# A change to a kernel

A Trainium2 kernel in raw Bass. Each change is traced through the code before it is run; then its result is given, and at the end why.

## The inputs

From the reference program:

~~~python
kernel_name = 'mk_recurrent_d1_jaxref_r8_ce7b84'
~~~

The reference program's inputs, by name, type and shape:

~~~text
L0_attn_x: float32 [8, 512, 128]
L0_attn_A: float32 [64, 64]
L0_attn_dt_A: float32 []
L0_attn_B_w: float32 [64, 128]
L0_attn_B_b: float32 [64]
L0_attn_C_w: float32 [64, 128]
L0_attn_C_b: float32 [64]
L0_attn_D_w: float32 [128, 64]
L0_attn_D_b: float32 [128]
L0_attn_conv_w: float32 [128, 1, 3]
L0_attn_conv_b: float32 [128]
L0_attn_gate_w: float32 [256, 128]
L0_attn_gate_b: float32 [256]
L0_attn_ln_in_g: float32 [128]
L0_attn_ln_in_b: float32 [128]
L0_attn_ln_st_g: float32 [64]
L0_attn_ln_st_b: float32 [64]
L0_ffn_ln_gamma: float32 [128]
L0_ffn_ln_beta: float32 [128]
L0_ffn_abel_w: float32 [128, 128]
L0_ffn_abel_b: float32 [128]
L0_ffn_moe_gate_w: float32 [128, 8]
L0_ffn_moe_gate_b: float32 [8]
L0_ffn_ew1: float32 [8, 128, 256]
L0_ffn_eb1: float32 [8, 256]
L0_ffn_ew2: float32 [8, 256, 128]
L0_ffn_eb2: float32 [8, 128]
L0_ffn_gens: float32 [3, 128, 128]
L0_ffn_gc_w: float32 [256, 1]
L0_ffn_gc_b: float32 [1]
~~~

## The kernel

This version passes the check below. Parts that the changes do not touch are left out, as marked.

~~~python
from contextlib import ExitStack
import concourse.bass as bass
from concourse import mybir
ALU = mybir.AluOpType
ACT = mybir.ActivationFunctionType
AX_X = mybir.AxisListType.X
F32 = mybir.dt.float32
BF16 = mybir.dt.bfloat16
I32 = mybir.dt.int32
P = 128
EPS = 1e-5
SCALE_STEPS = 5
TAYLOR = 10
UNROLL = 8
ROWS = 128
HALVES = 2
SEG = 16
ROUNDS = 5
RECORDS = 5
OUT_PLACES = 5
FIRST_STEP = 12
# ... lines 22 to 32 left out
def build(nc, I, out):
    NB, T, H = I["L0_attn_x"].shape
    S = I["L0_attn_A"].shape[0]
    E, _, F = I["L0_ffn_ew1"].shape
    NROT = I["L0_ffn_gens"].shape[0]
    K = F // P
    SUB = T // P
    NS = NB * SUB
    L = T // SEG
    W = P + 1
    RECORD = F + K * W + K + (W + 1) // 2
    Q = NS // HALVES
    HALF_TILES = Q * P * 2 // ROWS + E - 1
    HALF_ROWS = HALF_TILES * ROWS
    TILES = HALVES * HALF_TILES
    RW = P + 1
    JUNK = HALF_ROWS + 1
    CHUNK = 3
# ... lines 51 to 53 left out
    with ExitStack() as ctx:
        sems = {}
        def sem(name):
            if name not in sems:
                sems[name] = ctx.enter_context(nc.semaphore(name))
            return sems[name]
        def sb(name, shape, dt=F32):
            return ctx.enter_context(nc.sbuf_tensor(name, shape, dt))
        banks = [ctx.enter_context(nc.psum_tensor(f"bank{i}", [P, 512], F32)) for i in range(8)]
        ident = sb("ident", [P, P])
# ... lines 64 to 67 left out
        earlier = sb("earlier", [P, P])
# ... lines 69 to 124 left out
        experts = sb("experts", [P, E, RECORD])
# ... lines 126 to 147 left out
        Wst = late[:, 0:L * S].rearrange("p (k n) -> p k n", n=S)
        csT = late[:, L * S:2 * L * S].rearrange("p (k n) -> p k n", n=P)
        CT = xaT[:, :, 0:2 * P].rearrange("p b (m n) -> p b m n", n=P)
        Rho = sb("Rho", [P, L + 1])
        staged = sb("staged", [P, SUB, P])
        pulls = sb("pulls", [P, 4, SUB, 2, W])
# ... lines 154 to 161 left out
        hidden = desk[:, 12 * P:16 * P].rearrange("p (a k r) -> p a k r", a=2, k=K)
# ... lines 163 to 169 left out
        values = [buf(0), buf(1), buf(6), buf(4)]
        silus = [buf(2), buf(3)]
        abel_now = buf(5)
        gains = sb("gains", [P, 2, 7, SUB])
        weights = sb("weights", [P, NS, 2])
        dot_h = sb("dot_h", [P, NS])
        record = sb("record", [P, RECORDS, RECORD])
# ... lines 177 to 190 left out
        tile_at = sb("tile_at", [P, HALVES, HALF_TILES])
        slot_at = sb("slot_at", [P, HALVES, HALF_TILES])
        tile_i = sb("tile_i", [P, HALVES, HALF_TILES], I32)
        past = records[:, 0:TILES * (E - 1)].rearrange("p (h t e) -> p h t e", h=HALVES, e=E - 1)
        beyond = records[:, 3 * NS * E:3 * NS * E + TILES * E].rearrange("p (h t e) -> p h t e", h=HALVES, e=E)
        expert_f = sb("expert_f", [P, HALVES, HALF_TILES])
        expert_of = sb("expert_of", [P, TILES], I32)
        row_shift = sb("row_shift", [P, 2, HALVES, HALF_TILES])
        row_shift_i = sb("row_shift_i", [P, TILES], I32)
        token_rows_i = sb("token_rows_i", [P, TILES], I32)
        top = sb("top", [P, 6, NS])
        m1, m2, r_1, r_2, tw, margin = (top[:, i, :] for i in range(6))
        w1, w2 = weights[:, :, 0], weights[:, :, 1]
# ... lines 204 to 209 left out
        def front_sync(sp):
# ... lines 211 to 247 left out
            load(experts[:, :, 0:F], I["L0_ffn_ew1"].rearrange("e d f -> d e f"), "ew1_loaded")
            sp.wait_ge(sem("zero_ready"), 1)
            for h in range(HALVES):
# ... lines 251 to 256 left out
            sp.dma_start(experts[0:3, :, F + K * W + K:], eb2_parts.rearrange("e a w -> a e w")).then_inc(sem("eb2_stored"), 16)
        def front_gpsimd(pool):
# ... lines 259 to 263 left out
            def ones_where(out, base, compare):
                table(pool.memset(out, 0.0))
                return pool.affine_select(out=out, in_=out, compare_op=compare, fill=1.0, base=base, pattern=[[-1, P]], channel_multiplier=1)
            ones_where(ident[:, :], 0, ALU.not_equal).then_inc(sem("ident_ready"), 1)
            pool.memset(ones[:, :], 1.0).then_inc(sem("ones_ready"), 1)
            pool.wait_ge(sem("ident_ready"), 1)
            pool.tensor_copy(ident_gc[:, 0:P], ident[:, :])
# ... lines 271 to 282 left out
            table(pool.iota(iota_i[:, :], pattern=[[0, NS], [-1, E]], base=E, channel_multiplier=0))
            pool.tensor_copy(rank[:, :, :], iota_i[:, :].rearrange("p (s e) -> p s e", s=NS))
            pool.memset(experts[:, :, F + K * W + K:], 0.0)
# ... lines 286 to 291 left out
            table(pool.iota(tile_i[:, :, :], pattern=[[0, HALVES], [1, HALF_TILES]], base=0, channel_multiplier=0))
            table(pool.tensor_copy(tile_at[:, :, :], tile_i[:, :, :]))
            table(pool.iota(tile_i[:, :, :], pattern=[[0, HALVES], [P, HALF_TILES]], base=0, channel_multiplier=1))
            pool.tensor_copy(slot_at[:, :, :], tile_i[:, :, :])
            table(pool.iota(iota_i[:, 0:NS], pattern=[[0, HALVES], [2 * T, NB // HALVES], [2, SUB]], base=JUNK, channel_multiplier=2 * SUB))
# ... lines 297 to 303 left out
            def own(i, shape):
                return ident[0:3, i:i + 1].unsqueeze(2).broadcast_to([3] + shape)
# ... lines 306 to 334 left out
        def front_tensor(pe):
            def z_transposes(n):
# ... lines 337 to 339 left out
                for s in range(SUB):
                    t = pe.transpose(banks[7 * (n % 2)][:, s * P:(s + 1) * P], z_rows[:, n * SUB + s, :], ident[:, :])
                t.then_inc(sem("zT"), 1)
            def ew2_transposes(q):
                if q == 0:
                    pe.wait_ge(sem("ew2_loaded"), 16)
                for i in range(4):
                    t = pe.transpose(banks[3 + q][:, i * P:(i + 1) * P], ew2[:, 2 * q + i // K, i % K, :], ident[:, :])
# ... lines 348 to 361 left out
            def B_product(i):
# ... lines 363 to 365 left out
                elif i == 0:
# ... lines 367 to 387 left out
            for m in range(NROT):
                pe.transpose(banks[1][:, m * P:(m + 1) * P], gens[:, m, :], ident[:, :])
            pe.transpose(banks[1][0:S, 384:384 + S], A_in, ident[0:S, 0:S])
            pe.matmul(banks[2][0:S, 0:1], ones[0:1, 0:S], dt_row, start=True, stop=True).then_inc(sem("expm_in"), 1)
            for k in range(TAYLOR - 1, 0, -1):
# ... lines 393 to 396 left out
                if k == 8:
                    pe.wait_ge(sem("matrices_loaded"), 80)
                    for j in range(2):
                        pe.transpose(banks[0][:, j * P:(j + 1) * P], gate_w[:, j, :], ident[:, :])
                    for j in range(2):
                        pe.transpose(banks[0][:, 2 * P + j * S:2 * P + (j + 1) * S], BC_w[:, j, :], ident[0:S, 0:S])
                    pe.transpose(banks[0][:, 384:512], D_w[:, :, :].rearrange("p j n -> p (j n)"), ident[:, :]).then_inc(sem("small_T"), 1)
                if 4 <= k <= 7:
                    ew2_transposes(7 - k)
                if k == 3:
                    pe.wait_ge(sem("weights_loaded"), 16 * N_W)
                    pe.transpose(banks[7][:, 464:464 + E], eb2[:, :], ident[0:E, 0:E])
                    pe.transpose(banks[7][:, 480:480 + E * K], eb1_rows[:, :], ident[0:E * K, 0:E * K])
# ... lines 410 to 413 left out
            for m in range(4):
                t = pe.transpose(banks[2][:, m * P:(m + 1) * P], EX[:, m, :], ident[:, :])
# ... lines 416 to 419 left out
            for k in range(SCALE_STEPS):
# ... lines 421 to 432 left out
                elif k == 3:
# ... lines 434 to 438 left out
                elif k >= 2:
# ... lines 440 to 476 left out
            pe.matmul(banks[6][:, 256:256 + 2 * HALVES * E], earlier[:, :], places[:, :, :, Q - 1:NS:Q], start=True, stop=True)
            pe.matmul(banks[6][:, 288:288 + 2 * HALVES * E], ones[:, :], places[:, :, :, Q - 1:NS:Q], start=True, stop=True).then_inc(sem("count_sums"), 1)
# ... lines 479 to 485 left out
        def front_scalar(act):
# ... lines 487 to 493 left out
            def affine(n):
                act.wait_ge(sem("zT"), n + 1)
                z = banks[7 * (n % 2)][:, :]
                act.activation(xpad[:, n * SUB + 1:(n + 1) * SUB + 1, :], z.rearrange("p (k n) -> p k n", k=SUB), ACT.Identity,
                               bias=col["ln_in_b"], scale=col["ln_in_g"]).then_inc(sem("affine"), 1)
                act.activation(xT[:, n, :], z, ACT.Identity, bias=col["ln_beta"], scale=col["ln_gamma"]).then_inc(sem("zT_used"), 1)
            def conv_centre(i):
                n = conv_order[i]
                act.wait_ge(sem("affine"), n + 1)
                act.activation(conv_tile(n), xpad[:, n * SUB + 1:(n + 1) * SUB + 1, :], ACT.Identity, bias=col["conv_b"], scale=conv_w1)\
                   .then_inc(sem("conv_centre"), 1)
            def gate(i):
                act.wait_ge(sem("gate_in"), i + 1)
                act.activation(gi[:, conv_order[i], :], banks[3 + i % 2][:, :], ACT.Tanh, scale=0.5, bias=half_gate_b).then_inc(sem("gate_read"), 1)
            def rotated_copy(e):
                act.wait_ge(sem("ew2_rotated"), e + 1)
                act.copy(experts[:, e, F:F + K * W], banks[1 + e % 2][:, 0:K * W]).then_inc(sem("ew2r_ready"), 1)
# ... lines 511 to 529 left out
            act.copy(experts[:, :, F + K * W:F + K * W + K], banks[7][:, 480:480 + E * K].rearrange("p (e k) -> p e k", e=E))
# ... lines 531 to 534 left out
            for k in range(SCALE_STEPS + 1):
# ... lines 536 to 543 left out
                elif k <= 3:
                    affine(2 * k - 1)
                    affine(2 * k)
                elif k == 4:
# ... lines 548 to 576 left out
            act.activation(tw, margin, ACT.Tanh, scale=0.5).then_inc(sem("margin_tanh"), 1)
        def front_vector(dve):
# ... lines 579 to 594 left out
            def conv(*tiles):
                for i in tiles:
# ... lines 597 to 600 left out
                    elif n == 0:
# ... lines 602 to 622 left out
            def norm_statistics(part):
# ... lines 624 to 632 left out
                elif part == 1:
# ... lines 634 to 645 left out
            dve.tensor_reduce(first_col[:, :], ident[:, 0:P:SEG], AX_X, ALU.add)
            for c in range(2):
                dve.tensor_copy(pick[:, c, :].rearrange("k (a i) -> k a i", a=4),
                                ident[0:S, 32 * c:32 * c + 32].unsqueeze(1).broadcast_to([S, 4, 32]))
            dve.tensor_scalar(center[:, :], ident[0:S, 0:S], -1.0 / S, None, ALU.add)
# ... lines 651 to 661 left out
            for k in range(TAYLOR - 1, 0, -1):
# ... lines 663 to 665 left out
                elif k >= 3:
                    norm_statistics(5 - k)
                elif k == 2:
# ... lines 669 to 678 left out
            for k in range(SCALE_STEPS):
# ... lines 680 to 683 left out
                elif k == 3:
# ... lines 685 to 740 left out
            sums = banks[6][:, 256:256 + 2 * HALVES * E].rearrange("p (e j h) -> p h e j", h=HALVES, j=2)
            totals = banks[6][:, 288:288 + 2 * HALVES * E].rearrange("p (e j h) -> p h e j", h=HALVES, j=2)
# ... lines 743 to 754 left out
            all_places = places[:, :, :, :].rearrange("p e j (h q) -> p (e j h) q", h=HALVES)
            step(dve.tensor_tensor(all_places, all_places, shift_e[:, :, :, :].rearrange("p e j h -> p (e j h)").unsqueeze(2).broadcast_to([P, 2 * HALVES * E, Q]), ALU.add), "routing_step")
# ... lines 757 to 769 left out
            step(dve.tensor_tensor(past, ends_e[:, :, 0:E - 1].unsqueeze(2).broadcast_to([P, HALVES, HALF_TILES, E - 1]),
                                   tile_at[:, :, :].unsqueeze(3).broadcast_to([P, HALVES, HALF_TILES, E - 1]), ALU.is_le), "routing_step")
            step(dve.tensor_reduce(expert_f[:, :, :], past, AX_X, ALU.add), "routing_step")
            dve.tensor_copy(expert_of[:, :], expert_f[:, :, :].rearrange("p h t -> p (h t)")).then_inc(sem("tiles_known"), 1)
            for i in range(2):
                step(dve.tensor_tensor(beyond, last_e[:, i].unsqueeze(2).broadcast_to([P, HALVES, HALF_TILES, E]),
                                       slot_at[:, :, :].unsqueeze(3).broadcast_to([P, HALVES, HALF_TILES, E]), ALU.is_lt), "routing_step")
# ... lines 777 to 779 left out
            dve.tensor_tensor(row_shift_i[:, :].rearrange("p (h t) -> p h t", h=HALVES), row_shift[:, 0], row_shift[:, 1], ALU.add).then_inc(sem("tiles_known"), 1)
# ... lines 781 to 788 left out
        def first_start(dve):
# ... lines 790 to 795 left out
            cubic(dve, y_now, z_now, y_now, "root", 1, MAGIC_LINEAR, MAGIC_CONST)
            dve.wait_ge(sem("root"), 1)
# ... lines 798 to 818 left out
        HALF = UNROLL // 2
        PER = L + 1
        PER0 = L - FIRST_STEP + 1
        BASE = PER0 + (ROUNDS - 1) * PER
        def turns(r):
            return PER0 + (r - 1) * PER if r else 0
        def roots_before(r):
            return PER0 + (r - 1) * L if r else 1
        psY, psS, psF = banks[0][:, 0:S], banks[0][:, S:3 * S], banks[0][0:1, 3 * S:3 * S + P]
        psN, psN2, psK = banks[0][:, S:2 * S], banks[0][:, 2 * S:3 * S], banks[0][:, 5 * S:6 * S]
        def state(r, k):
            return Wst[:, k, :] if r == ROUNDS - 1 else ring[:, k % UNROLL, :]
# ... lines 831 to 841 left out
        def root(dve, r, k, prev):
            turn = roots_before(r) + k - (0 if r else FIRST_STEP)
            rho = Rho[:, k:k + 1]
            if r < MAGIC_ROUNDS:
# ... lines 846 to 848 left out
                cubic(dve, rho, z_now, y_now, "root", turn, MAGIC_LINEAR, MAGIC_CONST)
            else:
# ... lines 851 to 854 left out
                if r < ROUNDS - NEWTON_ROUNDS:
                    cubic(dve, rho, z, rho, "root", turn)
                else:
                    dve.scalar_tensor_tensor(out=rho, in0=z, scalar=1.5, in1=rho, op0=ALU.add, op1=ALU.mult).then_inc(sem("root"), 1)
        def vector_step(dve, r, k, while_waiting):
            first = 0 if r else FIRST_STEP
            turn = turns(r) + k - first + 1
            prev = state(r, k - 1) if k > first else start_now
            dve.wait_ge(sem("state"), turn)
            dve.transpose(wT[:, :], prev).then_inc(sem("state_T"), 1)
            if k == first:
                while_waiting()
                if r == ROUNDS - 1:
                    dve.wait_ge(sem(f"scattered{HALVES - 1}"), 16 * 2 * Q)
# ... lines 869 to 871 left out
            root(dve, r, k, prev)
            while_waiting()
            dve.wait_ge(sem("root"), roots_before(r) + k - first)
            dve.wait_ge(sem("product"), turn)
            dve.scalar_tensor_tensor(out=state(r, k), in0=psY, scalar=Rho[:, k:k + 1], in1=Dv[:, k, :],
                                     op0=ALU.mult, op1=ALU.add).then_inc(sem("state"), 1)
        def vector_boundary(dve, r):
# ... lines 879 to 881 left out
            root(dve, r, L, last)
            dve.wait_ge(sem("root"), roots_before(r + 1))
            dve.tensor_scalar(ends[:, :], last, Rho[:, L:L + 1], None, ALU.mult).then_inc(sem("state_T"), 1)
            if MAGIC_ROUNDS - 1 <= r < ROUNDS - 1:
                unit = ROOT_SCALE if r + 1 < ROUNDS - NEWTON_ROUNDS else -0.5
                dve.scalar_tensor_tensor(out=guess_scale[:, 1:], in0=Rho[:, 1:], scalar=unit / S, in1=Rho[:, 1:], op0=ALU.mult, op1=ALU.mult)
                dve.scalar_tensor_tensor(out=guess_eps[:, 1:], in0=Rho[:, 1:], scalar=unit * EPS, in1=Rho[:, 1:], op0=ALU.mult, op1=ALU.mult)\
# ... lines 889 to 895 left out
            elif r < ROUNDS - 1:
# ... lines 897 to 906 left out
            if MAGIC_ROUNDS - 1 <= r < ROUNDS - 1:
                dve.wait_ge(sem("guess"), r - MAGIC_ROUNDS + 2)
        def secant_part(dve, r, k):
# ... lines 910 to 914 left out
            elif k == 2:
# ... lines 916 to 918 left out
            elif k == 3:
                dve.wait_ge(sem("secant"), 7 * (r - 2) + 1)
                dve.tensor_tensor_reduce(sqk[:, :], secant_x, secant_x, 1.0, 1e-30, ALU.mult, ALU.add, x_square).then_inc(sem("secant"), 1)
            elif k == 4:
                dve.wait_ge(sem("secant"), 7 * (r - 2) + 2)
                dve.reciprocal(x_inverse, x_square).then_inc(sem("secant"), 1)
            elif k == 5:
                dve.tensor_tensor_reduce(sqk[:, :], secant_x, secant_y, 1.0, 0.0, ALU.mult, ALU.add, x_dot).then_inc(sem("secant"), 1)
            elif k == 6:
# ... lines 928 to 930 left out
            elif k == 7 and r == 2:
# ... lines 932 to 959 left out
        def vector_round(dve, r):
# ... lines 961 to 984 left out
            at = BASE + r * PER
            dve.wait_ge(sem("cleared"), 1)
            dve.wait_ge(sem("state"), at)
            dve.tensor_copy(ring[:, UNROLL - 1, :], ends[:, :]).then_inc(sem("state"), 1)
            dve.wait_ge(sem("state"), at + 1)
# ... lines 990 to 992 left out
            dve.wait_ge(sem("product"), at + 1)
            dve.tensor_tensor(ring[:, 0, :], psY, Dv[:, 0, :], ALU.add).then_inc(sem("state"), 1)
            for k in range(1, UNROLL):
                if k == HALF:
                    dve.wait_ge(sem("stored"), r * (2 * L // HALF) + 4)
                step(at + k + 1, r * L + k, ring[:, k - 1, :], k, Dv[:, k, :])
            with dve.Fori(1, L // UNROLL) as j:
                for u in range(UNROLL):
                    if u % HALF == 0:
                        dve.wait_ge(sem("stored"), r * (2 * L // HALF) + j * 4 + 2 * (u // HALF) + 2)
                    dve.wait_ge(sem("state"), at + j * UNROLL + u + 1)
                    dve.tensor_copy(ends[:, :], Dv[:, ds(j * UNROLL + u, 1), :].squeeze(1)).then_inc(sem("d_copied"), 1)
                    dve.wait_ge(sem("d_copied"), r * (L - UNROLL) + (j - 1) * UNROLL + u + 1)
                    step(at + j * UNROLL + u + 1, r * L + j * UNROLL + u, ring[:, (u - 1) % UNROLL, :], u, ends[:, :])
            last = ring[:, UNROLL - 1, :]
            dve.wait_ge(sem("state"), at + PER)
            exact_root((r + 1) * L, last, Rho[:, L:L + 1])
            dve.tensor_scalar(ends[:, :], last, Rho[:, L:L + 1], None, ALU.mult).then_inc(sem("state_T"), 1)
            dve.wait_ge(sem("product"), at + PER)
# ... lines 1012 to 1019 left out
        def pool_round(pool, r):
            with pool.Fori(0, L // UNROLL) as j:
                for h in range(2):
                    at = j * UNROLL + h * HALF
                    part = slice(h * HALF, (h + 1) * HALF)
                    pool.wait_ge(sem("state"), BASE + r * PER + j * UNROLL + (h + 1) * HALF + 1)
                    pool.tensor_copy(Wst[:, ds(at, HALF), :], ring[:, part, :]).then_inc(sem("stored"), 1)
                    pool.tensor_copy(Rho[:, ds(at, HALF)], rs[:, part]).then_inc(sem("stored"), 1)
        def fallback(eng, one_round, redo):
            eng.wait_ge(sem("agreed"), 1)
            settled = eng.value_load(agreed[0:1, 0:1], min_val=0, max_val=1)
            with eng.If(settled < 1):
                if one_round is not None:
                    with eng.Fori(0, SEG) as r:
                        one_round(eng, r)
                redo(eng)
            eng.end_ifs()
        bank_in, bank_pre, bank_side = banks[5], banks[6], banks[7]
# ... lines 1038 to 1043 stand in the diff
            return r, k, t + 1 + r
        LAST = STEPS - L
        SLOTS = TILES + 3
        FIRST_SLOT = 20
        SLOT_AT = {}
# ... lines 1049 to 1051 left out
        assert len(SLOT_AT) == SLOTS
        LAST_SLOT = max(SLOT_AT)
        ABEL_AT = {0: 0, 4: 1, 8: 2, 12: 3, 16: 4, 25: 5, 43: 6, 61: 7}
        GATE_AT = {1: 0, 5: 1, 9: 2, 13: 3, 17: 4, 31: 5, 49: 6, 67: 7}
# ... lines 1056 to 1063 stand in the diff
            return banks[3 + g % 2][:, 0:W]
# ... lines 1065 to 1071 stand in the diff
                    at[:, 4:6, :].rearrange("p a s -> p (a s)").rearrange("p (s j) -> p s j", j=2), at[:, 6, :])
        def factor_part(dve, n, part):
            products, u, th, a, rest_g = factors(n)
            mine = slice(n * SUB, (n + 1) * SUB)
            if part == 0:
# ... lines 1077 to 1088 stand in the diff
                                         op0=ALU.add, op1=ALU.mult).then_inc(sem("factor"), 1)
                dve.tensor_scalar(rest_g, th, -0.5, 0.5, ALU.mult, ALU.add).then_inc(sem("factor"), 1)
        def value_part(dve, n, i):
            _, _, _, a, rest_g = factors(n)
# ... lines 1093 to 1099 stand in the diff
            if part < 2:
                t = dve.scalar_tensor_tensor(out=v[:, s, :], in0=pulls[:, n % 4, s, part, 0:P], scalar=a[:, s, part:part + 1], in1=v[:, s, :],
                                             op0=ALU.mult, op1=ALU.add)
                if s == SUB - 1:
                    t.then_inc(sem("value_part"), 1)
            else:
                t = dve.scalar_tensor_tensor(out=v[:, s, :], in0=abel[:, n, s, :], scalar=rest_g[:, s:s + 1], in1=v[:, s, :],
# ... lines 1107 to 1117 stand in the diff
            at = t - MIX_AT[n]
# ... lines 1119 to 1128 stand in the diff
            elif t == end + 3:
                gate_part(dve, n)
# ... lines 1131 to 1156 stand in the diff
                pe.wait_ge(sem("state_affine"), NB * again + n)
            else:
                pe.wait_ge(sem("rows_T"), TILES)
            for i in range(2):
                q = 2 * n + i
                t = pe.transpose(bank_in[:, i * P:(i + 1) * P], Wst[:, 2 * q:2 * q + 2, :].rearrange("p k n -> p (k n)"), ident[:, :])
            t.then_inc(sem("cs_T"), 1)
        def state_affine(act, again, n):
            act.wait_ge(sem("cs_T"), NB * again + n + 1)
            act.activation(csT[:, 2 * n:2 * n + 2, :], bank_in[:, 0:2 * P].rearrange("p (k n) -> p k n", k=2), ACT.Identity,
                           scale=col["ln_st_g"], bias=col["ln_st_b"]).then_inc(sem("state_affine"), 1)
# ... lines 1168 to 1171 left out
        def ssm_bank(n):
            return (bank_side, bank_pre)[n % 2]
        def ssm_product(pe, again, n):
# ... lines 1175 to 1179 left out
            o = ssm_bank(n)
            pe.matmul(o[:, :], ones3[:, :], D_b3, start=True, stop=False)
            for s in range(SUB):
                t = pe.matmul(o[:, s * P:(s + 1) * P], csT[:, 2 * n + s // 2, :], D_wT[:, s % 2, :], start=False, stop=(s == SUB - 1))
            t.then_inc(sem("ssm"), 1)
        def gated_ssm(dve, again, n):
# ... lines 1186 to 1192 stand in the diff
            pool.tensor_tensor(outb[:, n], outb[:, n], X[:, n * SUB:(n + 1) * SUB, :], ALU.add).then_inc(sem("final_rows"), 1)
        def store(sp, again, n):
            sp.wait_ge(sem("final_rows"), NB * again + n + 1)
            sp.dma_start(out.rearrange("b (q k) h -> (b q) k h", k=L)[:, n * SUB:(n + 1) * SUB, :], outb[:, n]).then_inc(sem("out_stored"), 16)
        def vector_redo(dve):
            dve.wait_ge(sem("out_stored"), 16 * NB)
            for n in range(NB):
                normalise(dve, 1, n)
# ... lines 1201 to 1212 left out
        def pool_redo(pool):
            for n in range(NB):
                residual(pool, 1, n)
        def store_redo(sp):
# ... lines 1217 to 1222 stand in the diff
        with nc.Block() as block:
            @block.tensor
            def _(pe):
                def abel_pre(n):
# ... lines 1227 to 1236 left out
                def abel_transposes(n):
                    pe.wait_ge(sem("abel"), n + 1)
# ... lines 1239 to 1248 left out
                def rows_transpose(g):
# ... lines 1250 to 1254 left out
                    pe.transpose(bank_in[:, 0:P], rows_in[:, g % (3 * CHUNK), 0:P], ident[:, :]).then_inc(sem("rows_seen"), 1)
                def layer1(g):
                    w, _, _, _ = record_of(g)
                    pe.wait_ge(sem(f"record{g % RECORDS}"), 16 * (g // RECORDS + 1))
# ... lines 1259 to 1262 left out
                def layer2(g):
                    _, w, _, bias = record_of(g)
                    pe.wait_ge(sem("hidden"), g + 1)
                    if g >= 2:
                        pe.wait_ge(sem("rows_copied_out"), g - 1)
                    o = out_bank(g)
# ... lines 1269 to 1274 stand in the diff
                front_tensor(pe)
                pe.wait_ge(sem("eb2_copied"), 1)
                pe.wait_ge(sem("ew2r_ready"), E)
# ... lines 1278 to 1280 left out
                keep_warm(12, 2)
                for t in range(STEPS):
                    r, k, turn = round_of(t)
                    if r == ROUNDS - 2 and k == 0:
                        pe.wait_ge(sem("state_T"), turn)
                        pe.matmul(psK, shift[:, :], start_now, start=True, stop=True)
# ... lines 1287 to 1294 stand in the diff
                            layer1(j - 2)
                        if j < TILES:
                            rows_transpose(j)
# ... lines 1298 to 1301 left out
                    if t in GATE_AT:
                        gate_pre(GATE_AT[t])
                    if t in ROWS_AT:
# ... lines 1305 to 1310 stand in the diff
                    n = tail_at(t, 9)
                    if n is not None:
                        ssm_product(pe, 0, n)
# ... lines 1314 to 1318 left out
                pe.transpose(psF, close[:, 0:1], ident[:, :]).then_inc(sem("close_row"), 1)
# ... lines 1320 to 1322 left out
            def _(act):
                def C_rows(n):
                    act.wait_ge(sem("C_proj"), n + 1)
                    for a in range(2):
                        half = slice(a * S, (a + 1) * S)
                        t = act.activation(CT[half, n, :, :], bank_side[half, :].rearrange("p (m a h) -> p m a h", m=2, a=2)[:, :, a, :],
                                           ACT.Identity, bias=C_b_col[half])
                    t.then_inc(sem("CT_copied"), 1)
                def abel_gelu(n):
# ... lines 1332 to 1334 left out
                    act.activation(abel_now, bank_pre[:, :].rearrange("p (s h) -> p s h", s=SUB), ACT.Gelu, bias=abel_b_col).then_inc(sem("abel"), 1)
                def gate_tanh(n):
                    act.wait_ge(sem("gate_pre"), n + 1)
                    act.activation(gi[:, n, :], bank_side[:, :], ACT.Tanh, scale=0.5).then_inc(sem("gate"), 1)
                def abel_copies(n):
# ... lines 1340 to 1342 left out
                    act.copy(abel[:, n, 0:3, :], three[:, :, 0:P])
                    act.copy(abel[:, n, 3, :], bank_side[:, 0:P])
                    act.activation(dot_h[:, q:q + 3], three[:, :, P], ACT.Identity, scale=0.5, bias=half_gc_b)
                    act.activation(dot_h[:, q + 3:q + 4], bank_side[:, P:W], ACT.Identity, scale=0.5, bias=half_gc_b).then_inc(sem("abel_rows"), 1)
                def rows_transposed(g):
# ... lines 1348 to 1350 left out
                    act.activation(rows_T[:, g % 2, :], bank_in[:, 0:P], ACT.Identity, scale=col["ln_gamma"], bias=col["ln_beta"]).then_inc(sem("rows_T"), 1)
                def gelus(g):
                    _, _, bias, _ = record_of(g)
# ... lines 1354 to 1356 left out
                    for k in range(K):
                        t = act.activation(hidden[:, g % 2, k, :], hidden_bank(g)[:, k * P:(k + 1) * P], ACT.Gelu, bias=bias[:, k:k + 1])
                    t.then_inc(sem("hidden"), 1)
                def rows_copied(g):
                    act.wait_ge(sem("rows_done"), g + 1)
                    if g >= OUT_PLACES:
                        act.wait_ge(sem(f"rows_out{g % OUT_PLACES}"), 16 * (g // OUT_PLACES))
# ... lines 1364 to 1369 stand in the diff
                        if 2 <= j < TILES + 2:
                            gelus(j - 2)
                        if j < TILES:
# ... lines 1373 to 1379 left out
                    if t in ROWS_AT:
                        abel_copies(ROWS_AT[t])
                    if t in C_AT:
# ... lines 1383 to 1388 stand in the diff
                fallback(act, None, scalar_redo)
            @block.vector
            def _(dve):
                def while_waiting(t):
                    for n in range(NB):
                        vector_mix(dve, n, t)
                    n = tail_at(t, 8)
                    if n is not None:
                        scaled_by_C(dve, 0, n)
# ... lines 1398 to 1403 stand in the diff
                    r, k, turn = round_of(t)
                    vector_step(dve, r, k, lambda: while_waiting(t))
                    secant_part(dve, r, k)
                    if k == L - 1:
                        vector_boundary(dve, r)
                normalise(dve, 0, NB - 1)
                scaled_by_C(dve, 0, NB - 2)
                vector_check(dve)
                scaled_by_C(dve, 0, NB - 1)
                for t in range(STEPS, STEPS + 12):
# ... lines 1414 to 1421 stand in the diff
                def scatter(i):
                    h, i = divmod(i, 2 * Q)
                    q, j = h * Q + i // 2, i % 2
# ... lines 1425 to 1432 left out
                def rows_back(g):
                    h = g // HALF_TILES
                    pool.wait_ge(sem("token_rows"), g // CHUNK + 1)
                    pool.wait_ge(sem("rows_copied_out"), g + 1)
# ... lines 1437 to 1440 left out
                pool.wait_ge(sem("rows_cleared"), 16 * HALVES)
# ... lines 1442 to 1444 left out
                for t in range(STEPS):
# ... lines 1446 to 1450 left out
                    if j is not None and 3 <= j:
                        rows_back(j - 3)
                    j = SLOT_AT.get(t)
                    if j is not None and j < TILES and j % CHUNK == 0:
# ... lines 1455 to 1469 stand in the diff
                def fetch(g):
                    e = sp.value_load(expert_of[0:1, g:g + 1], min_val=0, max_val=E - 1)
                    if g >= RECORDS:
                        sp.wait_ge(sem("rows_done"), g - RECORDS + 1)
                    sp.dma_start(record[:, g % RECORDS], experts[:, ds(e, 1), :].squeeze(1)).then_inc(sem(f"record{g % RECORDS}"), 16)
                def load_rows(c):
# ... lines 1476 to 1481 left out
                    at = (c % 3) * CHUNK
                    sp.dma_start(rows_in[:, at:at + CHUNK, :], sorted_rows[h][t * ROWS:(t + CHUNK) * ROWS, :].rearrange("(c p) h -> p c h", p=P))\
                      .then_inc(sem(f"rows_in{c % 3}"), 16)
                def pull(n):
                    h, i = divmod(n, NB // HALVES)
# ... lines 1487 to 1490 left out
                    if n >= 4:
                        sp.wait_ge(sem("ffn"), n - 3)
                    first = JUNK + i * 2 * T
                    sp.dma_start(pulls[:, n % 4], token_rows[h][first:first + 2 * T, :].rearrange("(p s j) w -> p s j w", p=P, j=2)).then_inc(sem(f"pulled{n % 4}"), 16)
# ... lines 1495 to 1500 left out
                for g in range(RECORDS):
# ... lines 1502 to 1504 left out
                for g in range(TILES):
                    if g + RECORDS < TILES:
                        fetch(g + RECORDS)
                    if g % CHUNK == 0 and g // CHUNK + 3 < TILES // CHUNK:
                        load_rows(g // CHUNK + 3)
                    if g == HALF_TILES + 5:
                        for n in range(NB // HALVES):
                            pull(n)
                for n in range(NB // HALVES, NB):
# ... lines 1514 to 1523 left out
def kernel(**inputs):
# ... lines 1525 to 1529 left out
    arrays, I = {}, {}
    for name in _INS:
# ... lines 1532 to 1535 left out
        I[name] = nc.dram_tensor(f"in_{name}", a.shape, _mybir.dt.from_np(a.dtype), kind="ExternalInput").ap()
# ... lines 1537 to 1540 left out
~~~

## The check

Each version is built for the chip and then run in the instruction-level simulator with its race detector on. The run must end, and the outputs must be finite and agree with the reference within bounds. A version can fail by a data race, a semaphore race, a deadlock, NaN or inf, wrong values, a read of memory that it has not written, or a refusal by the build. The simulator fills memory that was never written with NaN and refuses most reads of bytes that still belong to an earlier tile.

## Change 1, to the kernel above

~~~diff
--- before.py
+++ after.py
@@ -1038,6 +1038,9 @@
         gates = gi.rearrange("p b (s h) -> p b s h", s=SUB)
         abel = xT.rearrange("p b (s h) -> p b s h", s=SUB)
         outb = abel
+        neg_half = sb("neg_half", [P, P])
+        diagonals = experts[:, :, :].rearrange("p e r -> p (e r)")[:, 0:NB // HALVES * SUB * 2 * P]\
+            .rearrange("p (n s j h) -> p n s j h", n=NB // HALVES, s=SUB, j=2)
         STEPS = (L - FIRST_STEP) + (ROUNDS - 1) * L
         def round_of(t):
             r, k = divmod(t + FIRST_STEP, L)
@@ -1056,8 +1059,9 @@
         ROWS_AT = {3: 0, 7: 1, 11: 2, 15: 3, 19: 4, 37: 5, 55: 6, 73: 7}
         C_AT = {79: 0, 85: 1, 91: 2, 97: 3, 103: 4, 109: 5, 115: 6, 121: 7}
         SCATTER_LEAD = 32
-        MIX_AT = [79, 86, 93, 100, 121, 127, 133, 139]
-        VALUES_PER_STEP = [2, 2, 2, 2, 2, 2, 2, 3]
+        MIX_AT = [79, 86, 93, 100, 122, 127, 132, 137]
+        VALUES_PER_STEP = 2
+        SUMMED = NB // HALVES
         def hidden_bank(g):
             return banks[1 + g % 2][:, 0:F]
         def out_bank(g):
@@ -1065,7 +1069,11 @@
         def record_of(g):
             return fields(record[:, g % RECORDS])
         def value_steps(n):
-            return MIX_AT[n] + 5, MIX_AT[n] + 5 + (3 * SUB + VALUES_PER_STEP[n] - 1) // VALUES_PER_STEP[n]
+            return MIX_AT[n] + 5, MIX_AT[n] + 5 + (3 * SUB + VALUES_PER_STEP - 1) // VALUES_PER_STEP
+        def factors_before(n):
+            return 5 * min(n, SUMMED) + 4 * max(n - SUMMED, 0)
+        def summed_bank(n):
+            return banks[1 + n - SUMMED]
         def factors(n):
             at = gains[:, n % 2]
             return (at[:, 0:2, :].rearrange("p a s -> p (a s)").rearrange("p (s j) -> p s j", j=2), at[:, 2, :], at[:, 3, :],
@@ -1077,12 +1085,15 @@
                 dve.wait_ge(sem(f"pulled{n % 4}"), 16 * (n // 4 + 1))
                 dve.tensor_tensor(products, pulls[:, n % 4, :, :, P], weights[:, mine, :], ALU.mult).then_inc(sem("factor"), 1)
             elif part == 1:
-                dve.wait_ge(sem("factor"), 5 * n + 1)
+                dve.wait_ge(sem("factor"), factors_before(n) + 1)
                 dve.tensor_reduce(u, products, AX_X, ALU.add).then_inc(sem("factor"), 1)
             elif part == 2:
-                dve.wait_ge(sem("factor"), 5 * n + 2)
+                dve.wait_ge(sem("factor"), factors_before(n) + 2)
                 dve.wait_ge(sem("abel_rows"), n + 1)
                 dve.tensor_tensor(u, u, dot_h[:, mine], ALU.add).then_inc(sem("factor"), 1)
+            elif n >= SUMMED:
+                dve.wait_ge(sem("mix_tanh"), n + 1)
+                dve.tensor_scalar(rest_g, th, 1.0, None, ALU.add).then_inc(sem("factor"), 1)
             else:
                 dve.wait_ge(sem("mix_tanh"), n + 1)
                 dve.scalar_tensor_tensor(out=a, in0=th.unsqueeze(2).broadcast_to([P, SUB, 2]), scalar=1.0, in1=weights[:, mine, :],
@@ -1093,7 +1104,7 @@
             v = values[n % 4]
             part, s = divmod(i, SUB)
             if i == 0:
-                dve.wait_ge(sem("factor"), 5 * n + 5)
+                dve.wait_ge(sem("factor"), factors_before(n) + 5)
                 dve.wait_ge(sem("mix_rows"), n + 1)
             elif s == 0:
                 dve.wait_ge(sem("value_part"), 2 * n + part)
@@ -1107,11 +1118,29 @@
                                              op0=ALU.mult, op1=ALU.add)
                 if s == SUB - 1:
                     t.then_inc(sem("ffn"), 1)
+        def base_part(dve, n):
+            dve.wait_ge(sem("mix_rows"), n + 1)
+            dve.tensor_tensor(values[n % 4], values[n % 4], abel[:, n], ALU.add).then_inc(sem("base"), 1)
+        def summed_part(dve, n, s):
+            _, _, _, _, twice_g = factors(n)
+            v = values[n % 4]
+            if s == 0:
+                dve.wait_ge(sem("factor"), factors_before(n) + 4)
+                dve.wait_ge(sem("base"), n - SUMMED + 1)
+            dve.wait_ge(sem("summed"), (n - SUMMED) * SUB + s + 1)
+            t = dve.scalar_tensor_tensor(out=v[:, s, :], in0=summed_bank(n)[:, s * P:(s + 1) * P], scalar=twice_g[:, s:s + 1], in1=v[:, s, :],
+                                         op0=ALU.mult, op1=ALU.add)
+            if s == SUB - 1:
+                t.then_inc(sem("ffn"), 1)
         def silu_part(dve, n):
-            dve.wait_ge(sem("silu_tanh"), n + 1)
+            dve.wait_ge(sem("silu"), n + 1)
             v = values[n % 4]
             dve.scalar_tensor_tensor(out=v, in0=silus[n % 2], scalar=1.0, in1=v, op0=ALU.add, op1=ALU.mult).then_inc(sem("activated"), 1)
         def gate_part(dve, n):
+            if n >= SUMMED:
+                dve.wait_ge(sem("silu"), n + 1)
+                dve.scalar_tensor_tensor(out=gates[:, n], in0=gates[:, n], scalar=1.0, in1=silus[n % 2], op0=ALU.add, op1=ALU.mult).then_inc(sem("mixed"), 1)
+                return
             dve.wait_ge(sem("activated"), n + 1)
             dve.scalar_tensor_tensor(out=gates[:, n], in0=gates[:, n], scalar=1.0, in1=values[n % 4], op0=ALU.add, op1=ALU.mult).then_inc(sem("mixed"), 1)
         def vector_mix(dve, n, t):
@@ -1119,10 +1148,19 @@
             first, end = value_steps(n)
             if 0 <= at < 3:
                 factor_part(dve, n, at)
+                if n >= SUMMED and at == 2:
+                    base_part(dve, n)
             elif at == 4:
                 factor_part(dve, n, 3)
+                if n >= SUMMED:
+                    summed_part(dve, n, 0)
+            elif n >= SUMMED:
+                if 5 <= at < 4 + SUB:
+                    summed_part(dve, n, at - 4)
+                elif at == 10:
+                    gate_part(dve, n)
             elif first <= t < end:
-                for i in range((t - first) * VALUES_PER_STEP[n], min((t - first + 1) * VALUES_PER_STEP[n], 3 * SUB)):
+                for i in range((t - first) * VALUES_PER_STEP, min((t - first + 1) * VALUES_PER_STEP, 3 * SUB)):
                     value_part(dve, n, i)
             elif t == end + 2:
                 silu_part(dve, n)
@@ -1131,26 +1169,53 @@
         def scalar_mix(act, n, t):
             _, u, th, _, _ = factors(n)
             v = values[n % 4]
-            if t == MIX_AT[n] - 2:
-                if n >= 4:
-                    act.wait_ge(sem("mixed"), n - 3)
-                for s in range(SUB):
+            at = t - MIX_AT[n]
+            def x_rows(first, end):
+                for s in range(first, end):
                     q = n * SUB + s
                     i = act.activation(v[:, s, :], X[:, q, :], ACT.Identity, scale=r1[:, q:q + 1], bias=nm1[:, q:q + 1])
-                i.then_inc(sem("mix_rows"), 1)
+                if end == SUB:
+                    i.then_inc(sem("mix_rows"), 1)
+            if n < SUMMED and at == -2:
+                x_rows(0, SUB)
+            elif n >= SUMMED and -5 <= at < -1:
+                s = at + 5
+                if s == 0 and n == SUMMED:
+                    for p in range(RECORDS):
+                        act.wait_ge(sem(f"record{p}"), 16 * len(range(p, TILES, RECORDS)))
+                q = n * SUB + s
+                act.activation(diagonals[:, n - SUMMED, s, 0, :], ident[:, :], ACT.Identity, scale=weights[:, q, 0:1])
+                act.activation(diagonals[:, n - SUMMED, s, 1, :], ident[:, :], ACT.Identity, scale=weights[:, q, 1:2]).then_inc(sem("diagonal"), 1)
+            elif n >= SUMMED and at == -1:
+                act.wait_ge(sem("mixed"), n - SUMMED + 1)
+                x_rows(0, 2)
+            elif n >= SUMMED and at == 0:
+                x_rows(2, SUB)
             elif t == MIX_AT[n] + 2:
-                act.wait_ge(sem("factor"), 5 * n + 3)
+                act.wait_ge(sem("factor"), factors_before(n) + 3)
                 act.activation(th, u, ACT.Tanh).then_inc(sem("mix_tanh"), 1)
-            elif t == value_steps(n)[1]:
+            elif n >= SUMMED and at == 8:
+                act.wait_ge(sem("ffn"), n + 1)
+                if n - 2 >= SUMMED:
+                    act.wait_ge(sem("mixed"), n - 1)
+                else:
+                    act.wait_ge(sem("activated"), n - 1)
+                act.activation(silus[n % 2], v, ACT.Silu).then_inc(sem("silu"), 1)
+            elif n < SUMMED and t == value_steps(n)[1]:
                 act.wait_ge(sem("ffn"), n + 1)
                 if n >= 2:
                     act.wait_ge(sem("activated"), n - 1)
-                act.activation(silus[n % 2], v, ACT.Tanh, scale=0.5).then_inc(sem("silu_tanh"), 1)
+                act.activation(silus[n % 2], v, ACT.Tanh, scale=0.5).then_inc(sem("silu"), 1)
         def state_rows(n):
             return Wst[:, n * SUB:(n + 1) * SUB, :]
         def normalise(eng, again, n):
             r = Rho[:, n * SUB + 1:(n + 1) * SUB + 1]
             eng.tensor_tensor(state_rows(n), state_rows(n), r.unsqueeze(2).broadcast_to([P, SUB, S]), ALU.mult).then_inc(sem("normalised"), 1)
+        def normalise_rows(act, n):
+            act.wait_ge(sem("root"), roots_before(ROUNDS - 1) + (n + 1) * SUB)
+            for q in range(n * SUB, (n + 1) * SUB):
+                t = act.activation(Wst[:, q, :], Wst[:, q, :], ACT.Identity, scale=Rho[:, q + 1:q + 2])
+            t.then_inc(sem("normalised"), 1)
         def state_transposes(pe, again, n):
             pe.wait_ge(sem("normalised"), NB * again + n + 1)
             if again or n:
@@ -1186,7 +1251,7 @@
             dve.wait_ge(sem("ssm"), NB * again + n + 1)
             if not again:
                 dve.wait_ge(sem("mixed"), n + 1)
-            dve.scalar_tensor_tensor(out=outb[:, n], in0=ssm_bank(n)[:, :].rearrange("p (s h) -> p s h", s=SUB), scalar=0.25,
+            dve.scalar_tensor_tensor(out=outb[:, n], in0=ssm_bank(n)[:, :].rearrange("p (s h) -> p s h", s=SUB), scalar=0.25 if n < SUMMED else 0.5,
                                      in1=gates[:, n], op0=ALU.mult, op1=ALU.mult).then_inc(sem("gated_ssm"), 1)
         def residual(pool, again, n):
             pool.wait_ge(sem("gated_ssm"), NB * again + n + 1)
@@ -1217,6 +1282,11 @@
             for n in range(NB):
                 store(sp, 1, n)
             sp.wait_ge(sem("out_stored"), 16 * NB * 2)
+        def summed_at(t):
+            for n in range(SUMMED, NB):
+                if 0 <= t - MIX_AT[n] < SUB:
+                    return n, t - MIX_AT[n]
+            return None
         def tail_at(t, first):
             n, off = divmod(t - LAST - first, SUB)
             return n if off == 0 and 0 <= n < NB else None
@@ -1269,6 +1339,19 @@
                     for k in range(K):
                         pe.matmul(o, hidden[:, g % 2, k, :], w[k], start=(k == 0), stop=False)
                     pe.matmul(o, ones_all3[:, :], bias, start=False, stop=True).then_inc(sem("rows_done"), 1)
+                def summed_rows(n, s):
+                    if s == 0:
+                        pe.wait_ge(sem(f"pulled{n % 4}"), 16 * (n // 4 + 1))
+                    if (n, s) == (SUMMED, 0):
+                        pe.wait_ge(sem("neg_half"), 1)
+                        pe.wait_ge(sem("hidden"), TILES)
+                        pe.wait_ge(sem("rows_copied_out"), TILES)
+                    pe.wait_ge(sem("diagonal"), (n - SUMMED) * SUB + s + 1)
+                    o = summed_bank(n)[:, s * P:(s + 1) * P]
+                    pe.matmul(o, neg_half[:, :], abel[:, n, s, :], start=True, stop=False)
+                    for j in range(2):
+                        t = pe.matmul(o, diagonals[:, n - SUMMED, s, j, :], pulls[:, n % 4, s, j, 0:P], start=False, stop=(j == 1))
+                    t.then_inc(sem("summed"), 1)
                 def keep_warm(times, bank):
                     for _ in range(times):
                         pe.matmul(banks[bank][:, :], ones_all3[:, :], bias_all3[:, 1].rearrange("p s h -> p (s h)"), start=True, stop=True)
@@ -1287,8 +1370,10 @@
                     tensor_step(pe, turn)
                     if t < FIRST_SLOT:
                         keep_warm(2, 2)
-                    elif t > LAST_SLOT:
-                        keep_warm(4, 1)
+                    elif t > LAST_SLOT and t not in C_AT and tail_at(t, 6) is None and tail_at(t, 9) is None and summed_at(t) is None:
+                        if t >= MIX_AT[NB - 1]:
+                            pe.wait_ge(sem("ffn"), SUMMED + 1)
+                        keep_warm(4, 4 if MIX_AT[SUMMED] <= t < MIX_AT[NB - 1] else 1)
                     if t in SLOT_AT:
                         j = SLOT_AT[t]
                         if 2 <= j < TILES + 2:
@@ -1305,6 +1390,8 @@
                         abel_transposes(ROWS_AT[t])
                     if t in C_AT:
                         C_proj(C_AT[t])
+                    if summed_at(t) is not None:
+                        summed_rows(*summed_at(t))
                     n = tail_at(t, 6)
                     if n is not None:
                         state_transposes(pe, 0, n)
@@ -1364,6 +1451,7 @@
                     act.copy(rows_out[:, g % OUT_PLACES, :], out_bank(g)).then_inc(sem("rows_copied_out"), 1)
                 front_scalar(act)
                 act.wait_ge(sem("weights_ready"), 1)
+                act.activation(neg_half[:, :], ident[:, :], ACT.Identity, scale=-0.5).then_inc(sem("neg_half"), 1)
                 for t in range(STEPS + 12):
                     if t in SLOT_AT:
                         j = SLOT_AT[t]
@@ -1383,6 +1471,9 @@
                         C_rows(C_AT[t])
                     for n in range(NB):
                         scalar_mix(act, n, t)
+                    n = tail_at(t, 5)
+                    if n is not None and n < NB - 1:
+                        normalise_rows(act, n)
                     n = tail_at(t, 6)
                     if n is not None:
                         state_affine(act, 0, n)
@@ -1398,6 +1489,9 @@
                     n = tail_at(t, 11)
                     if n is not None:
                         gated_ssm(dve, 0, n)
+                    n = tail_at(t, 12)
+                    if n is not None:
+                        residual(dve, 0, n)
                 front_vector(dve)
                 first_start(dve)
                 for t in range(STEPS):
@@ -1414,8 +1508,11 @@
                     for n in range(NB):
                         vector_mix(dve, n, t)
                 vector_verdict(dve)
+                residual(dve, 0, NB - 3)
                 gated_ssm(dve, 0, NB - 2)
+                residual(dve, 0, NB - 2)
                 gated_ssm(dve, 0, NB - 1)
+                residual(dve, 0, NB - 1)
                 fallback(dve, vector_round, vector_redo)
             @block.gpsimd
             def _(pool):
@@ -1455,15 +1552,6 @@
                         if j == 0:
                             pool.wait_ge(sem("tiles_known"), 2)
                         row_numbers(j // CHUNK)
-                    n = tail_at(t, 5)
-                    if n is not None:
-                        pool.wait_ge(sem("root"), roots_before(ROUNDS - 1) + (n + 1) * SUB)
-                        normalise(pool, 0, n)
-                    n = tail_at(t, 12)
-                    if n is not None:
-                        residual(pool, 0, n)
-                for n in range(NB - 3, NB):
-                    residual(pool, 0, n)
                 fallback(pool, pool_round, pool_redo)
             @block.sync
             def _(sp):
~~~

### Trace

1. Hunks, in diff order.
 - `neg_half` [P,P] is a new SBUF tensor. `diagonals` is a view over `experts`.
 - `MIX_AT` becomes 79,86,93,100,122,127,132,137; `VALUES_PER_STEP` becomes 2; `SUMMED` is 4.
 - `factors_before` and `summed_bank` (banks 1 to 4) are new.
 - `factor_part`, `value_part`: new counts on `factor`; part 3 for n>=4 writes only `rest_g`.
 - `base_part`, `summed_part` are new on DVE, with semaphores `base`, `summed`, `ffn`. `silu_tanh` becomes `silu`. `gate_part` has a second form.
 - `vector_mix`, `scalar_mix`: new schedules; ACT builds diagonals and runs `Silu`.
 - `normalise_rows` moves from Pool to ACT.
 - `gated_ssm` uses 0.5 for n>=4.
 - PE gains `summed_rows`; `keep_warm` changes its bank and conditions.
 - `residual` moves from Pool to DVE; the Pool blocks go.

2. Shapes. Eight `MIX_AT` entries give NB=8. `L * S` views and the slices of four tiles per row block fit SUB=4, L=32, P=128. STEPS = 20+4*32 = 148 and LAST = 116. `2 * HALVES * E` fills 256:288, so E=8; K=2, F=256, RECORD = 256+258+2+65 = 581. `experts` holds 8*581 = 4648 columns; `diagonals` takes 4*4*2*128 = 4096. It fits, and `(e r)` is contiguous. HALF_TILES = 32+7 = 39, TILES = 78. SBUF grows by 512 bytes per partition.

3. Can a record fetch still read `experts` when ACT overwrites it? The first diagonal is at t=117, after `act.wait_ge(sem(f"record{p}"), 16 * len(range(p, TILES, RECORDS)))`: 16 fetches for p=0..2 and 15 for p=3,4, in total 78. Each wait needs the full count of its semaphore, so every DMA read has completed. Could this hang? Fetch 77 waits `rows_done` 73, from the slot of j=75 at most. The slot table is left out; 81 slots start at t=20, and the old schedule used second-half pulls at t=121. Nothing printed makes j=75 depend on ACT beyond t=117.

4. First reads of the new operands. `neg_half` is written from `ident`; ACT has already waited `zT`, which PE transposes through `ident` produced, so `ident` is written. PE waits `neg_half` 1. `weights` follows ACT's `weights_ready`; the DVE line raising it is left out. PE waits `diagonal` (n-4)*4+s+1. ACT writes `abel` rows (t<=73) before those diagonals in its FIFO, so that wait covers `abel` too. `pulled{n % 4}` at 32 covers the second pull; no third pull overwrites it.

5. Arithmetic. PE forms -abel/2 + sum(weights*pull), since a diagonal stationary scales each row. DVE computes (th+1)*that + x + abel. The old form was x + sum((th+1)*weights*pull) + (0.5-0.5*th)*abel. Expanding the new one gives abel*(1 - 0.5 - 0.5*th), the same value. Old gating: (tanh+1)*v is 2*silu, times (gate tanh+1), times 0.25. New: silu*(gate tanh+1)*0.5. Equal, and the redo path picks its scale by the same n.

6. `factor` counts. n=0..3 make 5 each, n=4..7 make 4: parts 0,1,2,3. For n=4 the waits are 21, 22, then ACT 23, and `summed_part` 24. For n=5 the base is 24; for n=7 it is 32 and the last wait 36. `value_part` waits `factors_before(n)+5` only for n<4. Closed. `base` reaches n-3 at at==2, after `mix_rows` n+1, which ACT raises at at==0.

7. Buffer reuse. x rows for n=4 at t=121 wait `mixed` 1 (gate 0 at t=93), the last reader of `values[0]`; n=7 at t=136 waits 4 (gate 3 at t=114). `silus[0]` for n=4 waits `activated` 3, the old DVE read of n=2; for n=6 it waits `mixed` 5, the direct read by gate 4. n=5 and n=7 wait `activated` 4 and `mixed` 6. All name the right reader. `gains[n % 2]` for n=6 starts at t=132; n=4 last reads it at t=129.

8. PSUM banks between uses. n=4..7 take banks 1, 2, 3, 4. Before the first write PE waits `hidden` 78 and `rows_copied_out` 78, freeing all four from ACT. `keep_warm` writes bank 4 for 122<=t<137, before n=7 starts at 137; from 143 it writes bank 1 after `ffn` 5, so DVE has finished n=4. `start=True` for s=1 clears written-bits for the whole bank, but group s=0 is complete by then and its data stays.

9. Within one bank: can DVE read s=0 while PE writes s=3? PE issues s=3 at at==3, after `tensor_step`; DVE reads s=0 at at==4 after `summed` 1 only. For n=4 DVE at t=126 has waited the product of t=125, which precedes `summed_rows(4,3)` on PE. No printed line orders these two accesses to bank 1, whose columns are disjoint (0:128 and 384:512). The Trainium skill's PSUM page says that two engines in one bank and quadrant collide even at different columns when they overlap in time. This stays a hazard. Between the product and this read DVE runs the state update, a transpose, the root work (part left out), `factor_part(…, 3)` and a wait on it; PE has three 128-column products to do. Overlap in time looks unlikely, though unproved.

10. At at==5,6,7 DVE reads s=1,2,3. PE has no more writes to that bank; s=3 is awaited by its own count. `gated_ssm` overwrites `abel[:, n]` through `outb` only after DVE has waited all four `summed` counts, so PE's reads are ordered.

11. `normalise_rows` waits the same root counts as Pool did. n=0 at t=121 waits root of k=4, raised by DVE at t=120, after it read state 3. ACT's loop runs to t=159, so `n < NB - 1` stops n=7 at t=149; DVE does n=7. Could DVE's increment meet PE's wait for 7? PE waits 7 at t=146, before product 147, and DVE waits that product before normalising n=7. Ordered.

12. Hang check. ACT at t=130 waits `ffn` 5 from DVE t=129. PE through t=129 needs `normalised` 2 (ACT t=125) and n=5 diagonals (ACT t<=125). PE at t=146 needs `normalised` 7 from ACT t=145, whose `ffn` 8 comes from DVE t=144 and root 28 from t=144. DVE gate 7 at t=147 needs `silu` 8 from ACT t=145. PE's `ffn` 5 wait at t>=137 is met at t=129. No cycle.

13. Residuals on DVE: t=128+4n covers n=0..4; after the loop 5, 6, 7 follow, each behind its `gated_ssm` (5 at t=147, then 6 and 7). Every n is raised once on `final_rows`, in order. Pool's redo adds later ones after DVE's redo. DVE may read both SBUF inputs, and they start on partition 0. `Silu` is a listed ScalarE function.

14. Weighing. Data, counts, arithmetic and progress all close. The riskiest access is DVE's read of `summed_bank(n)` at at==4: its bytes are closed by `dve.wait_ge(sem("summed"), ...)`, but its bank is separated from PE's s=3 write only by schedule. If the checker demands order per bank, that is a data race; otherwise nothing fails. The forecast is a pass, with that bank conflict as the main doubt.

Verdict before the run: it passes the check (chance of passing: 64 in 100).

### Result

The version failed with a data race.

~~~text
PsumBankConflict: PSUM bank conflict (core 0): DVE READ(bank1) and the earlier PE WRITE(bank1) both use PSUM bank 1, partitions 0-31, and nothing orders them: the earlier instruction is PE instruction #1903 and engine DVE is only synchronized with PE instructions through #1900.
Prior Instruction I-2776 :  PE Matmult out=[dt.float32@bank1_set+384:[[512, 128], [1, 128]]] in=[dt.float32@pulls_set+903:[[4128, 128], [1, 128]], dt.float32@experts_set+896:[[4648, 128], [1, 128]]] start_tensor_calc=False stop_tensor_calc=True tile_size=(128, 128) tile_position=(0, 0)  update:S[summed]++1
Current Instruction I-6497 : DVE TensorScalarPtr wait:S[summed]>=1 out=[dt.float32@xpad_set:[[4352, 128], [1, 128]]] in=[dt.float32@bank1_set:[[512, 128], [1, 128]], dt.float32@gains_set+24:[[56, 128], [1, 1]], dt.float32@xpad_set:[[4352, 128], [1, 128]]] op0=AluOpType.mult reverse0=False op1=AluOpType.add reverse1=False apply_transpose=False is_tensor_scalar_addr=False is_scalar_tensor_tensor=True is_tensor_tensor_scan=False negate_second_output=False 
~~~

## Trying a fix

Step 9 found this fault: the DVE read waits `summed` 1, known through PE #1900, while PE #1903 writes bank 1 at column 384. DVE must wait for the bank's last group before its first read; `summed_part` serves all four banks.

~~~diff
--- before.py
+++ after.py
@@ -1128,5 +1128,5 @@
                 dve.wait_ge(sem("factor"), factors_before(n) + 4)
                 dve.wait_ge(sem("base"), n - SUMMED + 1)
-            dve.wait_ge(sem("summed"), (n - SUMMED) * SUB + s + 1)
+                dve.wait_ge(sem("summed"), (n - SUMMED + 1) * SUB)
             t = dve.scalar_tensor_tensor(out=v[:, s, :], in0=summed_bank(n)[:, s * P:(s + 1) * P], scalar=twice_g[:, s:s + 1], in1=v[:, s, :],
                                          op0=ALU.mult, op1=ALU.add)
~~~

The waits become 4, 8, 12 and 16, one before each bank's first read, so every PE write to that bank comes first. PE issues the last group at `at == 3` and needs nothing from DVE's `at == 4`, so no cycle appears in the printed lines. Later PE increments follow the counted ones. The remaining risk is a second fault in the tail, such as the moved normalisation or residuals, where some lines are left out. Chance of passing: 82 in 100.

The patched version passed the check.

The run confirms that waiting for all four groups removes the reported conflict and exposes no second fault; the patched version was not run on a chip. The patch cures the fault: all writes of a bank's four groups now precede DVE's first read of them. The try's "every PE write to that bank comes first" goes too far: from t=143 `keep_warm` writes bank 1 after DVE's reads, ordered by PE's wait for `ffn` 5. PE #1900 in the try is not what the wait for `summed` 1 alone gives, since PE raises that count at t=122; it fits the product of t=125 that step 9 names, ahead of the group s=3 that ends in #1903. It gives up the s=0 read starting before the bank's last group is done; the pieces of the sum and their schedule stay. No other printed place needs the same repair.

## Why change 1 failed

The deciding rule comes from the message: accesses by two engines to one bank and partition group must be ordered, whatever the columns. Before the change DVE formed these sums from `pulls` in SBUF, so this read of PSUM did not exist. A chip is exposed too: an overlap raises `PSUM_COLLISION` and can return wrong data, with no arbitration. Whether the two overlap in time was not run.

The trace in hindsight. Step 9 reached the exact pair and wrote "No printed line orders these two accesses to bank 1", then let "Overlap in time looks unlikely, though unproved" soften it. Step 14 followed with "If the checker demands order per bank, that is a data race; otherwise nothing fails". The check names a data race as a failure, and elapsed work on two engines orders nothing, so it could not close the pair. Step 9's own facts pointed to a failure, and the forecast of a pass in step 14 was the false step.

Step 10 gives no ordering line for the read of s=1. It is `dve.wait_ge(sem("product"), turn)` of the previous t: for n=4 the read is at t=127, after the product of t=126, which PE issues behind s=3. So only the s=0 read was exposed, and it recurs for n=5, 6 and 7 at t=131, 136 and 141. The patched version's one wait at s=0 covers all four.

Step 14's "Data, counts, arithmetic and progress all close" leaves out the bank order that step 9 had found open.

To carry over. When a change makes one engine fill a PSUM bank in column pieces while another reads it piece by piece, check that each read is ordered against each write to that bank and quadrant, whichever comes first. Waiting for the last write before the first read is one way. A count for the read's own columns does not order it against the later writes to the other columns, and a guess about timing orders nothing.
